# A change to a kernel

A Trainium2 kernel in raw Bass. Each change is traced through the code before it is run; then its result is given, and at the end why.

## The inputs

From the reference program:

~~~python
kernel_name = 'mk_rec_standalone_d1_rec_r8_31b990'
~~~

The reference program's inputs, by name, type and shape:

~~~text
r_numerical: float32 [512, 13]
r_cat_features: int32 [26, 512]
L0_rec_tables: float32 [26, 6250, 128]
L0_rec_w_wide: float32 [13, 1]
L0_rec_b_wide: float32 [1]
L0_rec_W1: float32 [3341, 256]
L0_rec_b1: float32 [256]
L0_rec_W2: float32 [256, 128]
L0_rec_b2: float32 [128]
L0_rec_W3: float32 [128, 1]
L0_rec_b3: float32 [1]
~~~

## The kernel

This version passes the check below.

~~~python
from contextlib import ExitStack
import concourse.bass as bass
from concourse import mybir
F32 = mybir.dt.float32
I32 = mybir.dt.int32
U32 = mybir.dt.uint32
ALU = mybir.AluOpType
ACT = mybir.ActivationFunctionType
P = 128
GROUP = 2
HALVES = 2
def build(nc, num, cat, tables, w_wide, b_wide, W1, b1, W2, b2, W3, b3, out):
    B, NUM = num.shape
    T, V, D = tables.shape
    H1, H2 = W2.shape
    CH = B // P
    STEPS = T // GROUP
    KH = H1 // P
    K0 = NUM + 1
    NW = H1 + D
    TILES = CH * GROUP
    CPH = CH // HALVES
    assert B == CH * P and D == P and T == STEPS * GROUP and H2 == P and T * CH <= P
    rows = tables.rearrange("t v d -> (t v) d")
    w1_rows = W1[NUM:NUM + T * D, :].rearrange("(t d) n -> d t n", d=D)
    ctx = ExitStack()
    with ctx:
        def sb(name, shape, dt=F32):
            return ctx.enter_context(nc.sbuf_tensor(name, shape, dt))
        def bank(name):
            return ctx.enter_context(nc.psum_tensor(name, [P, 512], F32))
        def sem(name):
            return ctx.enter_context(nc.semaphore(name))
        cat_sb = sb("cat_sb", [T * CH, P], I32)
        wrap = sb("wrap", [T * CH, P])
        wrapped = sb("wrapped", [T * CH, P])
        clamped = sb("clamped", [T * CH, P])
        base_i = sb("base_i", [P, T, CH], I32)
        base = sb("base", [P, T, CH])
        row_idx = sb("row_idx", [P, T * CH], I32)
        staged = sb("staged", [P, GROUP * CH], I32)
        ident = sb("ident", [P, P])
        w1 = sb("w1", [P, T, NW])
        w1_num = sb("w1_num", [K0, NW])
        w_wide_sb = sb("w_wide_sb", [K0, 1])
        w2 = sb("w2", [P, KH, H2])
        b2_sb = sb("b2_sb", [H2, 1])
        w3 = sb("w3", [H2, 1])
        b3_sb = sb("b3_sb", [P, 1])
        table_warm = sb("table_warm", [1, 1])
        num_sb = sb("num_sb", [P, CH, K0])
        num_t = sb("num_t", [K0, CH, P])
        wide = sb("wide", [P, CH])
        emb = sb("emb", [P, CH, GROUP, D])
        emb_t = sb("emb_t", [P, CH, GROUP, P])
        h1 = sb("h1", [P, CH, H1])
        h1_t = sb("h1_t", [P, CH, KH, P])
        h2_t = sb("h2_t", [H2, CH, P])
        logit = sb("logit", [P, CH])
        y = sb("y", [P, CH, D])
        acc = [bank(f"acc{c}") for c in range(CH)]
        turn = [bank(f"turn{i}") for i in range(2)]
        hid = bank("hid")
        deep = bank("deep")
        cat_loaded = sem("cat_loaded")
        num_loaded = sem("num_loaded")
        small_loaded = sem("small_loaded")
        w2_loaded = sem("w2_loaded")
        w1_loaded = sem("w1_loaded")
        consts = sem("consts")
        index_steps = sem("index_steps")
        index_turned = sem("index_turned")
        rows_ready = sem("rows_ready")
        padded = sem("padded")
        idents = sem("idents")
        num_turned = sem("num_turned")
        num_copied = sem("num_copied")
        wide_done = sem("wide_done")
        wide_ready = sem("wide_ready")
        staged_ready = [sem(f"staged_ready{h}") for h in range(HALVES)]
        slot_free = sem("slot_free")
        gathered = [sem(f"gathered{c}") for c in range(CH)]
        turned = [sem(f"turned{c}") for c in range(CH)]
        copied = [sem(f"copied{c}") for c in range(CH)]
        used = [sem(f"used{c}") for c in range(CH)]
        summed = sem("summed")
        h1_ready = sem("h1_ready")
        h1_turned = sem("h1_turned")
        h1_copied = sem("h1_copied")
        h2_done = sem("h2_done")
        h2_ready = sem("h2_ready")
        dnn_done = sem("dnn_done")
        logit_ready = sem("logit_ready")
        y_ready = sem("y_ready")
        stored = sem("stored")
        SMALL = 7
        W1_PARTS = 13
        block = ctx.enter_context(nc.Block())
        @block.sync
        def _(sp):
            sp.dma_start(cat_sb[:, :], cat.rearrange("t (c p) -> (t c) p", p=P)).then_inc(cat_loaded, 16)
            sp.wait_ge(padded, 3)
            sp.dma_start(num_sb[:, :, 0:NUM], num.rearrange("(c p) k -> p c k", p=P)).then_inc(num_loaded, 16)
            sp.dma_start(w1_num[0:NUM, 0:H1], W1[0:NUM, :]).then_inc(small_loaded, 16)
            sp.dma_start(w1_num[NUM:K0, 0:H1], b1.unsqueeze(0)).then_inc(small_loaded, 16)
            sp.dma_start(w_wide_sb[0:NUM, :], w_wide).then_inc(small_loaded, 16)
            sp.dma_start(w_wide_sb[NUM:K0, :], b_wide.unsqueeze(0)).then_inc(small_loaded, 16)
            sp.dma_start(b2_sb[:, :], b2.unsqueeze(1)).then_inc(small_loaded, 16)
            sp.dma_start(w3[:, :], W3).then_inc(small_loaded, 16)
            sp.dma_start(b3_sb[:, :], b3.partition_broadcast(P)).then_inc(small_loaded, 16)
            sp.dma_start(w2[:, :, :], W2.rearrange("(k p) n -> p k n", p=P)).then_inc(w2_loaded, 16)
            for c in range(CH):
                sp.wait_ge(y_ready, c + 1)
                sp.dma_start(out[c * P:(c + 1) * P, :], y[:, c, :]).then_inc(stored, 16)
            sp.wait_ge(stored, 16 * CH)
        @block.gpsimd
        def _(gp):
            nc.gpsimd.memset(ident[:, :], 0.0).then_inc(consts, 1)
            gp.wait_ge(consts, 1)
            nc.gpsimd.affine_select(out=ident[:, :], in_=ident[:, :], compare_op=ALU.not_equal, fill=1.0,
                                    base=0, pattern=[[-1, P]], channel_multiplier=1).then_inc(consts, 1)
            nc.gpsimd.iota(base_i[:, :, :], pattern=[[V, T], [0, CH]], base=0,
                           channel_multiplier=0).then_inc(consts, 1)
            def gathers(step, first=False):
                for c in range(CH):
                    half = c // CPH
                    if c % CPH == 0:
                        gp.wait_ge(staged_ready[half], step + 1)
                    if not first:
                        gp.wait_ge(turned[c], step)
                        gp.sem_inc(slot_free, 1)
                    for g in range(GROUP):
                        nc.gpsimd.indirect_dma_start(
                            emb[:, c, g, :], None, rows,
                            bass.IndirectOffsetOnAxis(ap=staged[:, c * GROUP + g:c * GROUP + g + 1], axis=0),
                        ).then_inc(gathered[c], 16)
            gathers(0, first=True)
            with gp.Fori(1, STEPS) as step:
                gathers(step)
        @block.tensor
        def _(pe):
            def turn_group(step, c, first=False):
                pe.wait_ge(gathered[c], 16 * GROUP * (step + 1))
                if c >= 2:
                    pe.wait_ge(copied[c - 2], step + 1)
                elif not first:
                    pe.wait_ge(copied[c + 2], step)
                for g in range(GROUP):
                    mm = nc.tensor.transpose(turn[c % 2][:, g * P:(g + 1) * P], emb[:, c, g, :], ident[:, :])
                mm.then_inc(turned[c], 1)
            def sum_group(step, c, last=False):
                pe.wait_ge(copied[c], step + 1)
                for g in range(GROUP):
                    mm = nc.tensor.matmul(acc[c][:, 0:NW], emb_t[:, c, g, :],
                                          w1[:, GROUP * step + g, :], start=False, stop=last and g == GROUP - 1)
                mm.then_inc(used[c], 1)
            pe.wait_ge(consts, 2)
            pe.wait_ge(index_steps, 3)
            nc.tensor.transpose(hid[:, 0:T * CH], clamped[:, :], ident[0:T * CH, 0:T * CH]).then_inc(index_turned, 1)
            pe.wait_ge(num_loaded, 16)
            for c in range(CH):
                mm = nc.tensor.transpose(deep[0:K0, c * P:(c + 1) * P], num_sb[:, c, :], ident[:, :])
            mm.then_inc(num_turned, 1)
            pe.wait_ge(num_copied, 1)
            pe.wait_ge(small_loaded, 16 * SMALL)
            for c in range(CH):
                nc.tensor.matmul(acc[c][:, 0:NW], num_t[:, c, :], w1_num[:, :], start=True, stop=False)
            for c in range(CH):
                mm = nc.tensor.matmul(turn[1][:, c:c + 1], num_t[:, c, :], w_wide_sb[:, :], start=True, stop=True)
            mm.then_inc(wide_done, 1)
            pe.wait_ge(wide_ready, 1)
            turn_group(0, 0, first=True)
            pe.wait_ge(idents, 1)
            pe.wait_ge(w1_loaded, 16 * W1_PARTS)
            def whole_step(step, first=False):
                for c in range(CH):
                    if c < CH - 1:
                        turn_group(step, c + 1, first=first)
                    else:
                        turn_group(step + 1, 0)
                    sum_group(step, c)
            whole_step(0, first=True)
            with pe.Fori(1, STEPS - 1) as step:
                whole_step(step)
            last = STEPS - 1
            def turn_h1(c):
                pe.wait_ge(h1_ready, c + 1)
                if c >= 1:
                    pe.wait_ge(h1_copied, c)
                for k in range(KH):
                    mm = nc.tensor.transpose(hid[:, k * P:(k + 1) * P], h1[:, c, k * P:(k + 1) * P], ident[:, :])
                mm.then_inc(h1_turned, 1)
            def layer2(c):
                pe.wait_ge(h1_copied, c + 1)
                if c == 0:
                    pe.wait_ge(w2_loaded, 16)
                if c >= 1:
                    pe.wait_ge(h2_ready, c)
                for k in range(KH):
                    mm = nc.tensor.matmul(deep[:, 0:P], w2[:, k, :], h1_t[:, c, k, :],
                                          start=(k == 0), stop=(k == KH - 1))
                mm.then_inc(h2_done, 1)
            def layer3(c):
                pe.wait_ge(h2_ready, c + 1)
                if c >= 1:
                    pe.wait_ge(logit_ready, c)
                nc.tensor.matmul(hid[:, 256 + c:257 + c], h2_t[:, c, :], w3[:, :],
                                 start=True, stop=True).then_inc(dnn_done, 1)
            for c in range(CH):
                if c < CH - 1:
                    turn_group(last, c + 1)
                sum_group(last, c, last=True)
                turn_h1(c)
                layer2(c)
                layer3(c)
        @block.vector
        def _(dve):
            nc.vector.memset(w1_num[:, H1:NW], 0.0).then_inc(padded, 1)
            nc.vector.memset(num_sb[:, :, NUM:K0], 1.0).then_inc(padded, 1)
            nc.vector.memset(b3_sb[:, :], 0.0).then_inc(padded, 1)
            dve.wait_ge(cat_loaded, 16)
            nc.vector.tensor_scalar(wrap[:, :], cat_sb[:, :], 0.0, float(V), ALU.is_lt, ALU.mult).then_inc(index_steps, 1)
            dve.wait_ge(index_steps, 1)
            nc.vector.tensor_tensor(wrapped[:, :], wrap[:, :], cat_sb[:, :], ALU.add).then_inc(index_steps, 1)
            dve.wait_ge(index_steps, 2)
            nc.vector.tensor_scalar(clamped[:, :], wrapped[:, :], 0.0, float(V - 1), ALU.max, ALU.min).then_inc(index_steps, 1)
            dve.wait_ge(consts, 3)
            nc.vector.tensor_copy(base[:, :, :], base_i[:, :, :]).then_inc(index_steps, 1)
            dve.wait_ge(index_steps, 4)
            dve.wait_ge(index_turned, 1)
            nc.vector.tensor_tensor(row_idx[:, :], hid[:, 0:T * CH], base[:, :, :].rearrange("p t c -> p (t c)"),
                                    ALU.add).then_inc(rows_ready, 1)
            dve.wait_ge(rows_ready, 1)
            by_step = row_idx[:, :].rearrange("p (s g c) -> p s c g", g=GROUP, c=CH)
            slots = staged[:, :].rearrange("p (c g) -> p c g", g=GROUP)
            def stage(step, half, first=False):
                if not first:
                    for c in range(half * CPH, (half + 1) * CPH):
                        dve.wait_ge(gathered[c], 16 * GROUP * step)
                src = row_idx[:, :].rearrange("p (s g c) -> p s c g", g=GROUP, c=CH)
                nc.vector.tensor_copy(slots[:, half * CPH:(half + 1) * CPH, :],
                                      src[:, bass.ds(step, 1), half * CPH:(half + 1) * CPH, :].squeeze(1)
                                      ).then_inc(staged_ready[half], 1)
            def copy_out(step, c, first=False):
                dve.wait_ge(turned[c], step + 1)
                if not first:
                    dve.wait_ge(used[c], step)
                nc.vector.tensor_copy(emb_t[:, c, :, :].rearrange("p g n -> p (g n)"),
                                      turn[c % 2][:, 0:GROUP * P]).then_inc(copied[c], 1)
            for half in range(HALVES):
                stage(0, half, first=True)
            dve.wait_ge(num_turned, 1)
            nc.vector.tensor_copy(num_t[:, :, :].rearrange("k c p -> k (c p)"), deep[0:K0, 0:CH * P]).then_inc(num_copied, 1)
            dve.wait_ge(wide_done, 1)
            nc.vector.tensor_scalar(wide[:, :], turn[1][:, 0:CH], 0.0, b3_sb[:, 0:1], ALU.max, ALU.add).then_inc(wide_ready, 1)
            for c in range(CH):
                copy_out(0, c, first=True)
                if c % CPH == CPH - 1:
                    stage(1, c // CPH)
            with dve.Fori(1, STEPS - 1) as step:
                for c in range(CH):
                    copy_out(step, c)
                    if c % CPH == CPH - 1:
                        stage(step + 1, c // CPH)
            last = STEPS - 1
            def tail(c):
                dve.wait_ge(used[c], STEPS)
                nc.vector.tensor_scalar(h1[:, c, :], acc[c][:, 0:H1], 0.0, None, ALU.max).then_inc(h1_ready, 1)
                dve.wait_ge(h1_turned, c + 1)
                nc.vector.tensor_copy(h1_t[:, c, :, :].rearrange("p k n -> p (k n)"), hid[:, 0:KH * P]).then_inc(h1_copied, 1)
                dve.wait_ge(h2_done, c + 1)
                nc.vector.tensor_scalar(h2_t[:, c, :], deep[:, 0:P], b2_sb[:, 0:1], 0.0, ALU.add, ALU.max).then_inc(h2_ready, 1)
                dve.wait_ge(dnn_done, c + 1)
                nc.vector.tensor_tensor(logit[:, c:c + 1], hid[:, 256 + c:257 + c], wide[:, c:c + 1], ALU.add).then_inc(logit_ready, 1)
            copy_out(last, 0)
            for c in range(CH):
                if c < CH - 1:
                    copy_out(last, c + 1)
                tail(c)
        @block.scalar
        def _(act):
            per = T // W1_PARTS
            for i in range(W1_PARTS):
                act.dma_start(w1[:, i * per:(i + 1) * per, 0:H1], w1_rows[:, i * per:(i + 1) * per, :]).then_inc(w1_loaded, 16)
            act.wait_ge(consts, 2)
            nc.scalar.activation(table_warm[:, :], ident[0:1, 0:1], ACT.Sigmoid)
            nc.scalar.activation(w1[:, :, H1:NW], ident[:, :].unsqueeze(1).broadcast_to([P, T, P]), ACT.Copy).then_inc(idents, 1)
            for c in range(CH):
                act.wait_ge(logit_ready, c + 1)
                nc.scalar.activation(y[:, c, :], acc[c][:, H1:NW], ACT.Sigmoid, bias=logit[:, c:c + 1]).then_inc(y_ready, 1)
_NAMES = ["r_numerical", "r_cat_features", "L0_rec_tables", "L0_rec_w_wide", "L0_rec_b_wide", "L0_rec_W1",
          "L0_rec_b1", "L0_rec_W2", "L0_rec_b2", "L0_rec_W3", "L0_rec_b3"]
def kernel(**inputs):
    import numpy as np
    import concourse.bacc as bacc
    from concourse import mybir
    from concourse.bass_utils import run_bass_kernel_spmd
    nc = bacc.Bacc("TRN2", target_bir_lowering=False, num_devices=1)
    arrays, args = {}, []
    for name in _NAMES:
        a = np.ascontiguousarray(inputs[name])
        arrays[f"in_{name}"] = a
        args.append(nc.dram_tensor(f"in_{name}", a.shape, mybir.dt.from_np(a.dtype), kind="ExternalInput").ap())
    shape = (inputs["r_numerical"].shape[0], inputs["L0_rec_tables"].shape[2])
    args.append(nc.dram_tensor("out", shape, mybir.dt.float32, kind="ExternalOutput").ap())
    build(nc, *args)
    result = run_bass_kernel_spmd(nc, [arrays], core_ids=[0])
    return result.results[0]["out"]
~~~

## The check

Each version is built for the chip and then run in the instruction-level simulator with its race detector on. The run must end, and the outputs must be finite and agree with the reference within bounds. A version can fail by a data race, a semaphore race, a deadlock, NaN or inf, wrong values, a read of memory that it has not written, or a refusal by the build. The simulator fills memory that was never written with NaN and refuses most reads of bytes that still belong to an earlier tile. The race detector takes semaphore waits and drains, with what follows from them, as order. Queue order serves between TensorE's matmuls and transposes, except in the row-tile case below; on another engine it does not order a compute instruction's write after an earlier compute instruction's read, whatever the distance. It also counts as data races, when nothing orders them, two engines on one PSUM bank and 32-partition quadrant, reads included; two matmuls from different row tiles of one tiling mode into one bank and quadrant; and two Pool instructions in which different Q7 cores both read or both write the same 16 partitions, the cores being counted from each operand's start partition. A wait on an engine's compute instruction covers its earlier compute instructions. Most reads of SBUF or PSUM bytes last written under another tensor's name are refused, padding included.

## Change 1, to the kernel above

~~~diff
--- before.py
+++ after.py
@@ -3,26 +3,22 @@
 from concourse import mybir
 F32 = mybir.dt.float32
 I32 = mybir.dt.int32
-U32 = mybir.dt.uint32
 ALU = mybir.AluOpType
 ACT = mybir.ActivationFunctionType
 P = 128
-GROUP = 2
-HALVES = 2
+PAIR = 2
 def build(nc, num, cat, tables, w_wide, b_wide, W1, b1, W2, b2, W3, b3, out):
     B, NUM = num.shape
     T, V, D = tables.shape
     H1, H2 = W2.shape
     CH = B // P
-    STEPS = T // GROUP
+    STEPS = T // PAIR
+    LAST = STEPS - 1
     KH = H1 // P
     K0 = NUM + 1
-    NW = H1 + D
-    TILES = CH * GROUP
-    CPH = CH // HALVES
-    assert B == CH * P and D == P and T == STEPS * GROUP and H2 == P and T * CH <= P
+    TABLE_DONE = 16 * CH
+    assert B == CH * P and D == P and T == STEPS * PAIR and H2 == P and KH == 2 and T * CH <= P
     rows = tables.rearrange("t v d -> (t v) d")
-    w1_rows = W1[NUM:NUM + T * D, :].rearrange("(t d) n -> d t n", d=D)
     ctx = ExitStack()
     with ctx:
         def sb(name, shape, dt=F32):
@@ -31,6 +27,10 @@
             return ctx.enter_context(nc.psum_tensor(name, [P, 512], F32))
         def sem(name):
             return ctx.enter_context(nc.semaphore(name))
+        def pair_of_sems(name):
+            return [sem(f"{name}{par}") for par in range(PAIR)]
+        def chunk(c):
+            return slice(c * P, (c + 1) * P)
         cat_sb = sb("cat_sb", [T * CH, P], I32)
         wrap = sb("wrap", [T * CH, P])
         wrapped = sb("wrapped", [T * CH, P])
@@ -38,256 +38,339 @@
         base_i = sb("base_i", [P, T, CH], I32)
         base = sb("base", [P, T, CH])
         row_idx = sb("row_idx", [P, T * CH], I32)
-        staged = sb("staged", [P, GROUP * CH], I32)
+        staged = sb("staged", [P, PAIR, CH], I32)
         ident = sb("ident", [P, P])
-        w1 = sb("w1", [P, T, NW])
-        w1_num = sb("w1_num", [K0, NW])
+        w1 = sb("w1", [P, PAIR, H1])
+        w1_num = sb("w1_num", [NUM, H1])
+        vec_rows = sb("vec_rows", [KH + 2, P])
+        vec_cols = sb("vec_cols", [P, KH + 2])
+        b1_col, b2_col, w3_col = vec_cols[:, 0:KH], vec_cols[:, KH:KH + 1], vec_cols[:, KH + 1:KH + 2]
         w_wide_sb = sb("w_wide_sb", [K0, 1])
         w2 = sb("w2", [P, KH, H2])
-        b2_sb = sb("b2_sb", [H2, 1])
-        w3 = sb("w3", [H2, 1])
         b3_sb = sb("b3_sb", [P, 1])
         table_warm = sb("table_warm", [1, 1])
         num_sb = sb("num_sb", [P, CH, K0])
-        num_t = sb("num_t", [K0, CH, P])
+        num_t = sb("num_t", [K0, B])
         wide = sb("wide", [P, CH])
-        emb = sb("emb", [P, CH, GROUP, D])
-        emb_t = sb("emb_t", [P, CH, GROUP, P])
-        h1 = sb("h1", [P, CH, H1])
-        h1_t = sb("h1_t", [P, CH, KH, P])
-        h2_t = sb("h2_t", [H2, CH, P])
+        emb = sb("emb", [P, PAIR, CH, D])
+        emb_t = sb("emb_t", [P, PAIR, B])
+        emb_sum = sb("emb_sum", [P, B])
+        h1 = sb("h1", [P, KH, B])
+        h2 = sb("h2", [H2, B])
         logit = sb("logit", [P, CH])
         y = sb("y", [P, CH, D])
-        acc = [bank(f"acc{c}") for c in range(CH)]
-        turn = [bank(f"turn{i}") for i in range(2)]
-        hid = bank("hid")
+        first_layer = [bank(f"first_layer{k}") for k in range(KH)]
+        turn = [bank(f"turn{par}") for par in range(PAIR)]
         deep = bank("deep")
+        sum_turned = [bank(f"sum_turned{i}") for i in range(2)]
+        scalars = bank("scalars")
         cat_loaded = sem("cat_loaded")
         num_loaded = sem("num_loaded")
         small_loaded = sem("small_loaded")
-        w2_loaded = sem("w2_loaded")
-        w1_loaded = sem("w1_loaded")
-        consts = sem("consts")
+        w1_loaded = pair_of_sems("w1_loaded")
+        ident_steps = sem("ident_steps")
+        base_ready = sem("base_ready")
+        ones_ready = sem("ones_ready")
+        vecs_ready = sem("vecs_ready")
         index_steps = sem("index_steps")
         index_turned = sem("index_turned")
         rows_ready = sem("rows_ready")
-        padded = sem("padded")
-        idents = sem("idents")
+        staged_ready = pair_of_sems("staged_ready")
         num_turned = sem("num_turned")
         num_copied = sem("num_copied")
-        wide_done = sem("wide_done")
+        scalars_done = sem("scalars_done")
         wide_ready = sem("wide_ready")
-        staged_ready = [sem(f"staged_ready{h}") for h in range(HALVES)]
         slot_free = sem("slot_free")
-        gathered = [sem(f"gathered{c}") for c in range(CH)]
-        turned = [sem(f"turned{c}") for c in range(CH)]
-        copied = [sem(f"copied{c}") for c in range(CH)]
-        used = [sem(f"used{c}") for c in range(CH)]
-        summed = sem("summed")
-        h1_ready = sem("h1_ready")
-        h1_turned = sem("h1_turned")
-        h1_copied = sem("h1_copied")
+        gathered = pair_of_sems("gathered")
+        turned = pair_of_sems("turned")
+        copied = pair_of_sems("copied")
+        added = pair_of_sems("added")
+        used = pair_of_sems("used")
+        tail_gathered = [sem(f"tail_gathered{c}") for c in range(CH)]
+        tail_turned = sem("tail_turned")
+        tail_copied = sem("tail_copied")
+        tail_added = sem("tail_added")
+        h1_done = sem("h1_done")
+        h1_low_ready = sem("h1_low_ready")
+        h1_high_ready = sem("h1_high_ready")
         h2_done = sem("h2_done")
         h2_ready = sem("h2_ready")
         dnn_done = sem("dnn_done")
         logit_ready = sem("logit_ready")
+        sum_done = sem("sum_done")
         y_ready = sem("y_ready")
         stored = sem("stored")
-        SMALL = 7
-        W1_PARTS = 13
+        SMALL = 8
         block = ctx.enter_context(nc.Block())
         @block.sync
         def _(sp):
             sp.dma_start(cat_sb[:, :], cat.rearrange("t (c p) -> (t c) p", p=P)).then_inc(cat_loaded, 16)
-            sp.wait_ge(padded, 3)
-            sp.dma_start(num_sb[:, :, 0:NUM], num.rearrange("(c p) k -> p c k", p=P)).then_inc(num_loaded, 16)
-            sp.dma_start(w1_num[0:NUM, 0:H1], W1[0:NUM, :]).then_inc(small_loaded, 16)
-            sp.dma_start(w1_num[NUM:K0, 0:H1], b1.unsqueeze(0)).then_inc(small_loaded, 16)
-            sp.dma_start(w_wide_sb[0:NUM, :], w_wide).then_inc(small_loaded, 16)
-            sp.dma_start(w_wide_sb[NUM:K0, :], b_wide.unsqueeze(0)).then_inc(small_loaded, 16)
-            sp.dma_start(b2_sb[:, :], b2.unsqueeze(1)).then_inc(small_loaded, 16)
-            sp.dma_start(w3[:, :], W3).then_inc(small_loaded, 16)
-            sp.dma_start(b3_sb[:, :], b3.partition_broadcast(P)).then_inc(small_loaded, 16)
-            sp.dma_start(w2[:, :, :], W2.rearrange("(k p) n -> p k n", p=P)).then_inc(w2_loaded, 16)
+            def load_w1(step, par, first=False):
+                if not first:
+                    sp.wait_ge(used[par], step)
+                sp.dma_start(w1[:, par, :], W1[bass.ds(NUM + (step * PAIR + par) * D, D), :]
+                             ).then_inc(w1_loaded[par], 16)
+            for par in range(PAIR):
+                load_w1(0, par, first=True)
+            with sp.Fori(1, STEPS) as step:
+                for par in range(PAIR):
+                    load_w1(step, par)
             for c in range(CH):
                 sp.wait_ge(y_ready, c + 1)
-                sp.dma_start(out[c * P:(c + 1) * P, :], y[:, c, :]).then_inc(stored, 16)
+                sp.dma_start(out[chunk(c), :], y[:, c, :]).then_inc(stored, 16)
             sp.wait_ge(stored, 16 * CH)
         @block.gpsimd
         def _(gp):
-            nc.gpsimd.memset(ident[:, :], 0.0).then_inc(consts, 1)
-            gp.wait_ge(consts, 1)
+            nc.gpsimd.memset(ident[:, :], 0.0).then_inc(ident_steps, 1)
+            gp.wait_ge(ident_steps, 1)
             nc.gpsimd.affine_select(out=ident[:, :], in_=ident[:, :], compare_op=ALU.not_equal, fill=1.0,
-                                    base=0, pattern=[[-1, P]], channel_multiplier=1).then_inc(consts, 1)
+                                    base=0, pattern=[[-1, P]], channel_multiplier=1).then_inc(ident_steps, 1)
             nc.gpsimd.iota(base_i[:, :, :], pattern=[[V, T], [0, CH]], base=0,
-                           channel_multiplier=0).then_inc(consts, 1)
-            def gathers(step, first=False):
+                           channel_multiplier=0).then_inc(base_ready, 1)
+            def gather(step, par, first=False, tail=False):
+                if first:
+                    gp.wait_ge(staged_ready[0], 1)
+                else:
+                    gp.wait_ge(staged_ready[par], step + 1 - par)
+                if not first:
+                    gp.wait_ge(turned[par], step)
+                    gp.sem_inc(slot_free, 1)
                 for c in range(CH):
-                    half = c // CPH
-                    if c % CPH == 0:
-                        gp.wait_ge(staged_ready[half], step + 1)
-                    if not first:
-                        gp.wait_ge(turned[c], step)
-                        gp.sem_inc(slot_free, 1)
-                    for g in range(GROUP):
-                        nc.gpsimd.indirect_dma_start(
-                            emb[:, c, g, :], None, rows,
-                            bass.IndirectOffsetOnAxis(ap=staged[:, c * GROUP + g:c * GROUP + g + 1], axis=0),
-                        ).then_inc(gathered[c], 16)
-            gathers(0, first=True)
-            with gp.Fori(1, STEPS) as step:
-                gathers(step)
+                    nc.gpsimd.indirect_dma_start(
+                        emb[:, par, c, :], None, rows,
+                        bass.IndirectOffsetOnAxis(ap=staged[:, par, c:c + 1], axis=0),
+                    ).then_inc(tail_gathered[c] if tail else gathered[par], 16)
+            for par in range(PAIR):
+                gather(0, par, first=True)
+            with gp.Fori(1, LAST) as step:
+                for par in range(PAIR):
+                    gather(step, par)
+            gather(LAST, 0)
+            gather(LAST, 1, tail=True)
         @block.tensor
         def _(pe):
-            def turn_group(step, c, first=False):
-                pe.wait_ge(gathered[c], 16 * GROUP * (step + 1))
-                if c >= 2:
-                    pe.wait_ge(copied[c - 2], step + 1)
-                elif not first:
-                    pe.wait_ge(copied[c + 2], step)
-                for g in range(GROUP):
-                    mm = nc.tensor.transpose(turn[c % 2][:, g * P:(g + 1) * P], emb[:, c, g, :], ident[:, :])
-                mm.then_inc(turned[c], 1)
-            def sum_group(step, c, last=False):
-                pe.wait_ge(copied[c], step + 1)
-                for g in range(GROUP):
-                    mm = nc.tensor.matmul(acc[c][:, 0:NW], emb_t[:, c, g, :],
-                                          w1[:, GROUP * step + g, :], start=False, stop=last and g == GROUP - 1)
-                mm.then_inc(used[c], 1)
-            pe.wait_ge(consts, 2)
+            pe.wait_ge(ident_steps, 2)
             pe.wait_ge(index_steps, 3)
-            nc.tensor.transpose(hid[:, 0:T * CH], clamped[:, :], ident[0:T * CH, 0:T * CH]).then_inc(index_turned, 1)
+            nc.tensor.transpose(sum_turned[0][:, 0:T * CH], clamped[:, :],
+                                ident[0:T * CH, 0:T * CH]).then_inc(index_turned, 1)
             pe.wait_ge(num_loaded, 16)
+            pe.wait_ge(ones_ready, 1)
             for c in range(CH):
-                mm = nc.tensor.transpose(deep[0:K0, c * P:(c + 1) * P], num_sb[:, c, :], ident[:, :])
+                mm = nc.tensor.transpose(deep[0:K0, chunk(c)], num_sb[:, c, :], ident[:, :])
             mm.then_inc(num_turned, 1)
             pe.wait_ge(num_copied, 1)
             pe.wait_ge(small_loaded, 16 * SMALL)
+            for k in range(KH):
+                nc.tensor.matmul(first_layer[k][:, :], w1_num[:, chunk(k)], num_t[0:NUM, :], start=True, stop=True)
             for c in range(CH):
-                nc.tensor.matmul(acc[c][:, 0:NW], num_t[:, c, :], w1_num[:, :], start=True, stop=False)
-            for c in range(CH):
-                mm = nc.tensor.matmul(turn[1][:, c:c + 1], num_t[:, c, :], w_wide_sb[:, :], start=True, stop=True)
-            mm.then_inc(wide_done, 1)
-            pe.wait_ge(wide_ready, 1)
-            turn_group(0, 0, first=True)
-            pe.wait_ge(idents, 1)
-            pe.wait_ge(w1_loaded, 16 * W1_PARTS)
-            def whole_step(step, first=False):
+                nc.tensor.matmul(scalars[:, CH + c:CH + c + 1], num_t[:, chunk(c)], w_wide_sb[:, :],
+                                 start=True, stop=True)
+            nc.tensor.transpose(scalars[:, 2 * CH:2 * CH + KH + 2], vec_rows[:, :], ident[0:KH + 2, 0:KH + 2]
+                                ).then_inc(scalars_done, 1)
+            def turn_table(step, par, first=False):
+                pe.wait_ge(gathered[par], TABLE_DONE * (step + 1))
+                if not first:
+                    pe.wait_ge(added[par], step)
                 for c in range(CH):
-                    if c < CH - 1:
-                        turn_group(step, c + 1, first=first)
-                    else:
-                        turn_group(step + 1, 0)
-                    sum_group(step, c)
-            whole_step(0, first=True)
-            with pe.Fori(1, STEPS - 1) as step:
-                whole_step(step)
-            last = STEPS - 1
-            def turn_h1(c):
-                pe.wait_ge(h1_ready, c + 1)
-                if c >= 1:
-                    pe.wait_ge(h1_copied, c)
+                    mm = nc.tensor.transpose(turn[par][:, chunk(c)], emb[:, par, c, :], ident[:, :])
+                mm.then_inc(turned[par], 1)
+            def sum_table(step, par):
+                pe.wait_ge(w1_loaded[par], 16 * (step + 1))
+                pe.wait_ge(copied[par], step + 1)
                 for k in range(KH):
-                    mm = nc.tensor.transpose(hid[:, k * P:(k + 1) * P], h1[:, c, k * P:(k + 1) * P], ident[:, :])
-                mm.then_inc(h1_turned, 1)
+                    mm = nc.tensor.matmul(first_layer[k][:, :], w1[:, par, chunk(k)], emb_t[:, par, :],
+                                          start=False, stop=False, skip_group_check=True)
+                mm.then_inc(used[par], 1)
+            turn_table(0, 0, first=True)
+            turn_table(0, 1, first=True)
+            sum_table(0, 0)
+            turn_table(1, 0)
+            sum_table(0, 1)
+            with pe.Fori(1, LAST) as step:
+                turn_table(step, 1)
+                sum_table(step, 0)
+                turn_table(step + 1, 0)
+                sum_table(step, 1)
+            def turn_chunk(c):
+                pe.wait_ge(tail_gathered[c], 16)
+                if c < 2:
+                    pe.wait_ge(added[(c + 1) % 2], LAST + c)
+                else:
+                    pe.wait_ge(tail_added, c - 1)
+                nc.tensor.transpose(turn[(c + 1) % 2][:, 0:P], emb[:, 1, c, :], ident[:, :]).then_inc(tail_turned, 1)
+            def sum_chunk(c):
+                if c == 0:
+                    pe.wait_ge(w1_loaded[1], 16 * STEPS)
+                else:
+                    pe.wait_ge(h1_low_ready, c)
+                    pe.wait_ge(h1_high_ready, c)
+                pe.wait_ge(tail_copied, c + 1)
+                for k in range(KH):
+                    mm = nc.tensor.matmul(first_layer[k][:, chunk(c)], w1[:, 1, chunk(k)], emb_t[:, 1, chunk(c)],
+                                          start=False, stop=False, skip_group_check=True)
+                mm.then_inc(h1_done, 1)
             def layer2(c):
-                pe.wait_ge(h1_copied, c + 1)
-                if c == 0:
-                    pe.wait_ge(w2_loaded, 16)
+                pe.wait_ge(h1_low_ready, c + 1)
+                pe.wait_ge(h1_high_ready, c + 1)
                 if c >= 1:
                     pe.wait_ge(h2_ready, c)
                 for k in range(KH):
-                    mm = nc.tensor.matmul(deep[:, 0:P], w2[:, k, :], h1_t[:, c, k, :],
+                    mm = nc.tensor.matmul(deep[:, chunk(c)], w2[:, k, :], h1[:, k, chunk(c)],
                                           start=(k == 0), stop=(k == KH - 1))
                 mm.then_inc(h2_done, 1)
             def layer3(c):
                 pe.wait_ge(h2_ready, c + 1)
-                if c >= 1:
+                if c == 0:
+                    pe.wait_ge(vecs_ready, 1)
+                else:
                     pe.wait_ge(logit_ready, c)
-                nc.tensor.matmul(hid[:, 256 + c:257 + c], h2_t[:, c, :], w3[:, :],
-                                 start=True, stop=True).then_inc(dnn_done, 1)
-            for c in range(CH):
-                if c < CH - 1:
-                    turn_group(last, c + 1)
-                sum_group(last, c, last=True)
-                turn_h1(c)
+                nc.tensor.matmul(scalars[:, c:c + 1], h2[:, chunk(c)], w3_col, start=True, stop=True
+                                 ).then_inc(dnn_done, 1)
+            def turn_sum(c):
+                pe.wait_ge(tail_added, c + 1)
+                if c >= 2:
+                    pe.wait_ge(y_ready, c - 1)
+                nc.tensor.transpose(sum_turned[c % 2][:, 0:P], emb_sum[:, chunk(c)], ident[:, :]).then_inc(sum_done, 1)
+            sum_table(LAST, 0)
+            turn_chunk(0)
+            sum_chunk(0)
+            for c in range(CH - 1):
+                turn_chunk(c + 1)
                 layer2(c)
+                sum_chunk(c + 1)
                 layer3(c)
+                turn_sum(c)
+            turn_sum(CH - 1)
+            layer2(CH - 1)
+            layer3(CH - 1)
         @block.vector
         def _(dve):
-            nc.vector.memset(w1_num[:, H1:NW], 0.0).then_inc(padded, 1)
-            nc.vector.memset(num_sb[:, :, NUM:K0], 1.0).then_inc(padded, 1)
-            nc.vector.memset(b3_sb[:, :], 0.0).then_inc(padded, 1)
+            nc.vector.memset(num_sb[:, :, NUM:K0], 1.0).then_inc(ones_ready, 1)
             dve.wait_ge(cat_loaded, 16)
-            nc.vector.tensor_scalar(wrap[:, :], cat_sb[:, :], 0.0, float(V), ALU.is_lt, ALU.mult).then_inc(index_steps, 1)
+            nc.vector.tensor_scalar(wrap[:, :], cat_sb[:, :], 0.0, float(V), ALU.is_lt, ALU.mult
+                                    ).then_inc(index_steps, 1)
             dve.wait_ge(index_steps, 1)
             nc.vector.tensor_tensor(wrapped[:, :], wrap[:, :], cat_sb[:, :], ALU.add).then_inc(index_steps, 1)
             dve.wait_ge(index_steps, 2)
-            nc.vector.tensor_scalar(clamped[:, :], wrapped[:, :], 0.0, float(V - 1), ALU.max, ALU.min).then_inc(index_steps, 1)
-            dve.wait_ge(consts, 3)
+            nc.vector.tensor_scalar(clamped[:, :], wrapped[:, :], 0.0, float(V - 1), ALU.max, ALU.min
+                                    ).then_inc(index_steps, 1)
+            dve.wait_ge(base_ready, 1)
             nc.vector.tensor_copy(base[:, :, :], base_i[:, :, :]).then_inc(index_steps, 1)
             dve.wait_ge(index_steps, 4)
             dve.wait_ge(index_turned, 1)
-            nc.vector.tensor_tensor(row_idx[:, :], hid[:, 0:T * CH], base[:, :, :].rearrange("p t c -> p (t c)"),
-                                    ALU.add).then_inc(rows_ready, 1)
-            dve.wait_ge(rows_ready, 1)
-            by_step = row_idx[:, :].rearrange("p (s g c) -> p s c g", g=GROUP, c=CH)
-            slots = staged[:, :].rearrange("p (c g) -> p c g", g=GROUP)
-            def stage(step, half, first=False):
-                if not first:
-                    for c in range(half * CPH, (half + 1) * CPH):
-                        dve.wait_ge(gathered[c], 16 * GROUP * step)
-                src = row_idx[:, :].rearrange("p (s g c) -> p s c g", g=GROUP, c=CH)
-                nc.vector.tensor_copy(slots[:, half * CPH:(half + 1) * CPH, :],
-                                      src[:, bass.ds(step, 1), half * CPH:(half + 1) * CPH, :].squeeze(1)
-                                      ).then_inc(staged_ready[half], 1)
-            def copy_out(step, c, first=False):
-                dve.wait_ge(turned[c], step + 1)
-                if not first:
-                    dve.wait_ge(used[c], step)
-                nc.vector.tensor_copy(emb_t[:, c, :, :].rearrange("p g n -> p (g n)"),
-                                      turn[c % 2][:, 0:GROUP * P]).then_inc(copied[c], 1)
-            for half in range(HALVES):
-                stage(0, half, first=True)
+            nc.vector.tensor_tensor(staged[:, :, :].rearrange("p t c -> p (t c)"), sum_turned[0][:, 0:PAIR * CH],
+                                    base[:, 0:PAIR, :].rearrange("p t c -> p (t c)"), ALU.add
+                                    ).then_inc(staged_ready[0], 1)
+            nc.vector.tensor_tensor(row_idx[:, :], sum_turned[0][:, 0:T * CH],
+                                    base[:, :, :].rearrange("p t c -> p (t c)"), ALU.add).then_inc(rows_ready, 1)
+            def stage(step, par, first=False):
+                if first:
+                    dve.wait_ge(rows_ready, 1)
+                dve.wait_ge(gathered[par], TABLE_DONE * step)
+                nc.vector.tensor_copy(staged[:, par, :], row_idx[:, bass.ds((step * PAIR + par) * CH, CH)]
+                                      ).then_inc(staged_ready[par], 1)
+            def add_table(step, par, first=False):
+                dve.wait_ge(copied[par], step + 1)
+                if first:
+                    nc.vector.tensor_copy(emb_sum[:, :], turn[par][:, :]).then_inc(added[par], 1)
+                    return
+                dve.wait_ge(added[1 - par], step + par)
+                nc.vector.tensor_tensor(emb_sum[:, :], turn[par][:, :], emb_sum[:, :], ALU.add
+                                        ).then_inc(added[par], 1)
             dve.wait_ge(num_turned, 1)
-            nc.vector.tensor_copy(num_t[:, :, :].rearrange("k c p -> k (c p)"), deep[0:K0, 0:CH * P]).then_inc(num_copied, 1)
-            dve.wait_ge(wide_done, 1)
-            nc.vector.tensor_scalar(wide[:, :], turn[1][:, 0:CH], 0.0, b3_sb[:, 0:1], ALU.max, ALU.add).then_inc(wide_ready, 1)
-            for c in range(CH):
-                copy_out(0, c, first=True)
-                if c % CPH == CPH - 1:
-                    stage(1, c // CPH)
-            with dve.Fori(1, STEPS - 1) as step:
-                for c in range(CH):
-                    copy_out(step, c)
-                    if c % CPH == CPH - 1:
-                        stage(step + 1, c // CPH)
-            last = STEPS - 1
-            def tail(c):
-                dve.wait_ge(used[c], STEPS)
-                nc.vector.tensor_scalar(h1[:, c, :], acc[c][:, 0:H1], 0.0, None, ALU.max).then_inc(h1_ready, 1)
-                dve.wait_ge(h1_turned, c + 1)
-                nc.vector.tensor_copy(h1_t[:, c, :, :].rearrange("p k n -> p (k n)"), hid[:, 0:KH * P]).then_inc(h1_copied, 1)
+            nc.vector.tensor_copy(num_t[:, :], deep[0:K0, :]).then_inc(num_copied, 1)
+            dve.wait_ge(scalars_done, 1)
+            dve.wait_ge(small_loaded, 16 * SMALL)
+            nc.vector.tensor_scalar(wide[:, :], scalars[:, CH:2 * CH], 0.0, b3_sb[:, 0:1], ALU.max, ALU.add
+                                    ).then_inc(wide_ready, 1)
+            nc.vector.tensor_copy(vec_cols[:, :], scalars[:, 2 * CH:2 * CH + KH + 2]).then_inc(vecs_ready, 1)
+            for par in range(PAIR):
+                stage(1, par, first=True)
+                add_table(0, par, first=(par == 0))
+            with dve.Fori(1, LAST) as step:
+                for par in range(PAIR):
+                    stage(step + 1, par)
+                    add_table(step, par)
+            add_table(LAST, 0)
+            def add_chunk(c):
+                dve.wait_ge(tail_copied, c + 1)
+                if c == 0:
+                    dve.wait_ge(added[0], STEPS)
+                nc.vector.tensor_tensor(emb_sum[:, chunk(c)], turn[(c + 1) % 2][:, 0:P], emb_sum[:, chunk(c)], ALU.add
+                                        ).then_inc(tail_added, 1)
+            def relu_h1_high(c):
+                dve.wait_ge(h1_done, c + 1)
+                if c == 0:
+                    dve.wait_ge(vecs_ready, 1)
+                nc.vector.tensor_scalar(h1[:, 1, chunk(c)], first_layer[1][:, chunk(c)], b1_col[:, 1:2], 0.0,
+                                        ALU.add, ALU.max).then_inc(h1_high_ready, 1)
+            def relu_h2(c):
                 dve.wait_ge(h2_done, c + 1)
-                nc.vector.tensor_scalar(h2_t[:, c, :], deep[:, 0:P], b2_sb[:, 0:1], 0.0, ALU.add, ALU.max).then_inc(h2_ready, 1)
+                nc.vector.tensor_scalar(h2[:, chunk(c)], deep[:, chunk(c)], b2_col, 0.0, ALU.add, ALU.max
+                                        ).then_inc(h2_ready, 1)
+            def add_wide(c):
                 dve.wait_ge(dnn_done, c + 1)
-                nc.vector.tensor_tensor(logit[:, c:c + 1], hid[:, 256 + c:257 + c], wide[:, c:c + 1], ALU.add).then_inc(logit_ready, 1)
-            copy_out(last, 0)
-            for c in range(CH):
-                if c < CH - 1:
-                    copy_out(last, c + 1)
-                tail(c)
+                if c == 0:
+                    dve.wait_ge(wide_ready, 1)
+                nc.vector.tensor_tensor(logit[:, c:c + 1], scalars[:, c:c + 1], wide[:, c:c + 1], ALU.add
+                                        ).then_inc(logit_ready, 1)
+            add_chunk(0)
+            relu_h1_high(0)
+            for c in range(CH - 1):
+                add_chunk(c + 1)
+                relu_h2(c)
+                relu_h1_high(c + 1)
+                add_wide(c)
+            relu_h2(CH - 1)
+            add_wide(CH - 1)
         @block.scalar
         def _(act):
-            per = T // W1_PARTS
-            for i in range(W1_PARTS):
-                act.dma_start(w1[:, i * per:(i + 1) * per, 0:H1], w1_rows[:, i * per:(i + 1) * per, :]).then_inc(w1_loaded, 16)
-            act.wait_ge(consts, 2)
+            act.wait_ge(ones_ready, 1)
+            act.dma_start(num_sb[:, :, 0:NUM], num.rearrange("(c p) k -> p c k", p=P)).then_inc(num_loaded, 16)
+            act.dma_start(w1_num[:, :], W1[0:NUM, :]).then_inc(small_loaded, 16)
+            act.dma_start(w_wide_sb[0:NUM, :], w_wide).then_inc(small_loaded, 16)
+            act.dma_start(w_wide_sb[NUM:K0, :], b_wide.unsqueeze(0)).then_inc(small_loaded, 16)
+            act.dma_start(b3_sb[:, :], b3.partition_broadcast(P)).then_inc(small_loaded, 16)
+            act.dma_start(vec_rows[0:KH, :], b1.rearrange("(k p) -> k p", p=P)).then_inc(small_loaded, 16)
+            act.dma_start(vec_rows[KH:KH + 1, :], b2.unsqueeze(0)).then_inc(small_loaded, 16)
+            act.dma_start(vec_rows[KH + 1:KH + 2, :], W3.rearrange("p a -> a p")).then_inc(small_loaded, 16)
+            act.dma_start(w2[:, :, :], W2.rearrange("(k p) n -> p k n", p=P)).then_inc(small_loaded, 16)
+            act.wait_ge(ident_steps, 2)
             nc.scalar.activation(table_warm[:, :], ident[0:1, 0:1], ACT.Sigmoid)
-            nc.scalar.activation(w1[:, :, H1:NW], ident[:, :].unsqueeze(1).broadcast_to([P, T, P]), ACT.Copy).then_inc(idents, 1)
-            for c in range(CH):
+            def copy_table(step, par, first=False):
+                act.wait_ge(turned[par], step + 1)
+                if not first:
+                    act.wait_ge(used[par], step)
+                nc.scalar.copy(emb_t[:, par, :], turn[par][:, :]).then_inc(copied[par], 1)
+            for par in range(PAIR):
+                copy_table(0, par, first=True)
+            with act.Fori(1, LAST) as step:
+                for par in range(PAIR):
+                    copy_table(step, par)
+            copy_table(LAST, 0)
+            def copy_chunk(c):
+                act.wait_ge(tail_turned, c + 1)
+                if c == 0:
+                    act.wait_ge(used[1], LAST)
+                nc.scalar.copy(emb_t[:, 1, chunk(c)], turn[(c + 1) % 2][:, 0:P]).then_inc(tail_copied, 1)
+            def relu_h1_low(c):
+                act.wait_ge(h1_done, c + 1)
+                if c == 0:
+                    act.wait_ge(vecs_ready, 1)
+                nc.scalar.activation(h1[:, 0, chunk(c)], first_layer[0][:, chunk(c)], ACT.Relu,
+                                     bias=b1_col[:, 0:1]).then_inc(h1_low_ready, 1)
+            def squash(c):
+                act.wait_ge(sum_done, c + 1)
                 act.wait_ge(logit_ready, c + 1)
-                nc.scalar.activation(y[:, c, :], acc[c][:, H1:NW], ACT.Sigmoid, bias=logit[:, c:c + 1]).then_inc(y_ready, 1)
+                nc.scalar.activation(y[:, c, :], sum_turned[c % 2][:, 0:P], ACT.Sigmoid,
+                                     bias=logit[:, c:c + 1]).then_inc(y_ready, 1)
+            copy_chunk(0)
+            relu_h1_low(0)
+            for c in range(CH - 1):
+                copy_chunk(c + 1)
+                relu_h1_low(c + 1)
+                squash(c)
+            squash(CH - 1)
 _NAMES = ["r_numerical", "r_cat_features", "L0_rec_tables", "L0_rec_w_wide", "L0_rec_b_wide", "L0_rec_W1",
           "L0_rec_b1", "L0_rec_W2", "L0_rec_b2", "L0_rec_W3", "L0_rec_b3"]
 def kernel(**inputs):
~~~

### Trace

1. Hunks, in order.
 - Constants: `GROUP`/`HALVES` become `PAIR = 2`. The loads imply T=26, CH=4, B=512, H1=256, KH=2, NUM=13, K0=14, so STEPS=13, LAST=12, TABLE_DONE=64.
 - Buffers: w1 shrinks to two table slots, and h1, emb_t and emb_sum are feature-major. vec_rows and vec_cols are new.
 - PSUM: first_layer x2, turn x2, deep, sum_turned x2, scalars.
 - Semaphores are renamed, most in pairs by `par`, with tail ones per chunk.
 - SP streams w1; Pool gathers one table at a time.
 - TensorE, VectorE and ScalarE get new main loops and a chunked tail. ScalarE issues the small loads.

2. Space. The banks number 2+2+1+2+1 = 8, each [P,512] fp32 = 2 KiB, which is exactly the PSUM. SBUF falls, since w1 goes from 26×384 to 2×256 words per partition.

3. Small loads. `SMALL = 8`: w1_num, w_wide, b_wide, b3, b1, b2, W3 and w2 make eight, and both waits ask for the whole total of 128. TensorE waits on it before w1_num, w_wide_sb and vec_rows, which also covers w2. VectorE waits on it before b3_sb. The dropped b3 memset is not missed, because the broadcast load fills all 128 partitions. vec_rows has 4 rows (two of b1, then b2 and W3), all loaded; `W3.rearrange("p a -> a p")` still steps one element. The column of ones is waited on by `pe.wait_ge(ones_ready, 1)`.

4. Index path. clamped, [104,128], is turned into `sum_turned[0][:, 0:104]`. VectorE adds base into staged (tables 0 and 1) and into row_idx, each with one PSUM input. Columns are t*CH+c, so `(step * PAIR + par) * CH` picks table 2·step+par. The largest slice is 100..104, inside row_idx.

5. Can a gather read a stale or early index? staged_ready[0] goes to 1 on the initial write; both first gathers wait on that. stage(1,0) makes it 2, and stage(1,1) makes staged_ready[1] 1. gather(1,0) asks 2 and gather(1,1) asks 1. At step 12 the demands are 13 and 12, against 1+12 and 12 increments. stage(s,par) overwrites after `dve.wait_ge(gathered[par], TABLE_DONE * step)`, the full count of every gather issued so far. No later gather of that par can already be adding, since it needs this stage. So the warning of the Trainium skill's page on DMA about two transfers sharing a semaphore is met by waiting for totals. The last par-1 gathers use `tail_gathered[c]`, one each.

6. emb reuse. gather(s,par) waits turned[par] ≥ s. Calls of turn_table for par 0: 0, 1, then 2..12, thirteen; for par 1: 0, then 1..11, twelve. gather(12,1) needs 12, which is reached.

7. w1 slots. load_w1(s,par) waits `used[par]` ≥ s; sum_table(s,par) waits w1_loaded[par] ≥ 16(s+1). The final par-1 load needs used[1] ≥ 12, given by steps 0..11, and `sum_chunk(0)` waits 16·13. The source ends at row 13+25·128+128 = 3341 = NUM+T·D, in bounds.

8. turn banks, with three engines on them. TensorE writes turn[par]; ScalarE copies after turned; VectorE adds after copied; TensorE rewrites after added[par] ≥ step. That is a chain, so ScalarE and VectorE never read one bank together. The skill's page on PSUM counts read against read as a collision, and `dve.wait_ge(copied[par], step + 1)` is the line that prevents it.

9. emb_sum read-modify-write: add(0,0) copies; add(0,1) waits added[0] ≥ 1; add(1,0) waits added[1] ≥ 1; add(12,0) waits added[1] ≥ 12. Each add follows the last one's completion. emb_t[par] is rewritten only after used[par] ≥ step.

10. Main loop for a cycle. After sum_table(0,1), TensorE at step 1 needs gathered[1] ≥ 128 and added[1] ≥ 1. VectorE did stage(1,1) then add(0,1), so both come. sum_table(1,0) needs copied[0] ≥ 2, and ScalarE needs turned[0] ≥ 2 and used[0] ≥ 1: met. turn_table(2,0) needs added[0] ≥ 2, and VectorE reaches it after stage(2,0), which needs only gathered[0] ≥ 128. Step 11 ends with turn_table(12,0) and sum_table(11,1). No cycle.

11. Accumulation. The number matmul covers all 512 columns of each first_layer bank with start=True; all later ones have start=False, so they add where the bits are set. No other start=True touches these banks. The groups after it never set stop and carry `skip_group_check=True`; the skill says the last-matmul flag has no hardware effect.

12. Tail, turn reuse. turn_chunk(0) writes turn[1] after added[1] ≥ 12; turn_chunk(1) writes turn[0] after added[0] ≥ 13, which add_table(12,0) gives. Chunks 2 and 3 wait tail_added ≥ 1 and 2, each covering the copy and the add of the same bank. copy_chunk(0) waits used[1] ≥ 12 before emb_t[:,1]. add_chunk(0) waits added[0] ≥ 13.

13. Does sum_chunk(c+1) write first_layer while a relu reads it? It waits h1_low_ready and h1_high_ready ≥ c+1 first. The two relus read different banks. `deep` is guarded by h2_ready, scalars by vecs_ready and then logit_ready, and sum_turned by `y_ready` ≥ c-1. turn_sum(0) into the old index bank comes after num_copied, a VectorE instruction later than the row_idx read. layer3's start=True clears bits only, and vec_cols is already copied out.

14. Tail for a cycle. At c=0: turn 1, layer2(0) needs low 1 and high 1, available. sum 1 needs tail_copied 2; ScalarE is past relu_low(0). layer3(0) needs relu_h2(0), before which VectorE has add_chunk(1), fed by the same copy. At c=1: layer2(1) needs low 2 and high 2, then sum 2 needs tail_copied 3, behind squash(0), which needs sum_done 1 and logit 1, both issued earlier. At c=2 the pattern repeats; turn_sum(2) needs y_ready 1. The end: turn_sum(3) needs y_ready 2 (squash 1) and tail_added 4, then layer2(3), layer3(3), squash(3). It drains.

15. Values. h1 = relu(sum + b1), with b1 by partition in `b1_col[:, k]`. h2 uses b2_col, and w3_col is waited on through vecs_ready. wide is relu plus b3 as before. y is the sigmoid of the turned-back embedding sum plus logit. All 26 tables enter both sums: 13 for par 0, 12 plus four chunks for par 1.

16. Weighing. No fault was found. The riskiest access is the double reading of turn[par], closed by the copied wait before each add and the added wait before each transpose. What remains is the builder's view of the register-offset load of W1 and of the unstopped groups, which the printed lines do not settle. The forecast is a pass.

Verdict before the run: it passes the check (chance of passing: 88 in 100).

### Result

The version passed the check.

## Why change 1 passed

A near version failed with a data race:

~~~text
PsumBankConflict: PSUM bank conflict (core 0): DVE READ(scalars) and the earlier PE WRITE(scalars) both use PSUM bank 6, partitions 0-31, and nothing orders them: the earlier instruction is PE instruction #12 and engine DVE is only synchronized with PE instructions through #11.
Prior Instruction I-217 :  PE Matmult out=[dt.float32@scalars_set+8:[[512, 128], [1, 4]]] in=[dt.float32@ident_set:[[128, 4], [1, 4]], dt.float32@vec_rows_set:[[128, 4], [1, 128]]] start_tensor_calc=True stop_tensor_calc=True is_transpose=True tile_size=(32, 128) tile_position=(0, 0)  update:S[vecs_turned]++1
[cut]
~~~

From that version to this one (the hunks that bear on the fault; 10 others are left out):

~~~diff
--- before.py
+++ after.py
@@ -72,5 +72,4 @@
         base_ready = sem("base_ready")
         ones_ready = sem("ones_ready")
-        vecs_turned = sem("vecs_turned")
         vecs_ready = sem("vecs_ready")
         index_steps = sem("index_steps")
@@ -80,5 +79,5 @@
         num_turned = sem("num_turned")
         num_copied = sem("num_copied")
-        wide_done = sem("wide_done")
+        scalars_done = sem("scalars_done")
         wide_ready = sem("wide_ready")
         slot_free = sem("slot_free")
@@ -163,15 +162,13 @@
             pe.wait_ge(small_loaded, 16 * SMALL)
             for k in range(KH):
-                nc.tensor.matmul(first_layer[k][:, :], w1_num[:, chunk(k)], num_t[0:NUM, :], start=True, stop=False)
+                nc.tensor.matmul(first_layer[k][:, :], w1_num[:, chunk(k)], num_t[0:NUM, :], start=True, stop=True)
             for c in range(CH):
-                mm = nc.tensor.matmul(scalars[:, CH + c:CH + c + 1], num_t[:, chunk(c)], w_wide_sb[:, :],
-                                      start=True, stop=True)
-            mm.then_inc(wide_done, 1)
+                nc.tensor.matmul(scalars[:, CH + c:CH + c + 1], num_t[:, chunk(c)], w_wide_sb[:, :],
+                                 start=True, stop=True)
             nc.tensor.transpose(scalars[:, 2 * CH:2 * CH + KH + 2], vec_rows[:, :], ident[0:KH + 2, 0:KH + 2]
-                                ).then_inc(vecs_turned, 1)
+                                ).then_inc(scalars_done, 1)
             def turn_table(step, par, first=False):
                 pe.wait_ge(gathered[par], TABLE_DONE * (step + 1))
                 if not first:
-                    pe.wait_ge(copied[par], step)
                     pe.wait_ge(added[par], step)
                 for c in range(CH):
@@ -271,9 +280,8 @@
             dve.wait_ge(num_turned, 1)
             nc.vector.tensor_copy(num_t[:, :], deep[0:K0, :]).then_inc(num_copied, 1)
-            dve.wait_ge(wide_done, 1)
+            dve.wait_ge(scalars_done, 1)
             dve.wait_ge(small_loaded, 16 * SMALL)
             nc.vector.tensor_scalar(wide[:, :], scalars[:, CH:2 * CH], 0.0, b3_sb[:, 0:1], ALU.max, ALU.add
                                     ).then_inc(wide_ready, 1)
-            dve.wait_ge(vecs_turned, 1)
             nc.vector.tensor_copy(vec_cols[:, :], scalars[:, 2 * CH:2 * CH + KH + 2]).then_inc(vecs_ready, 1)
             for par in range(PAIR):
~~~

The easy place to break is the bank `scalars`. TensorE writes the four wide columns, `CH + c`, and then transposes `vec_rows` into columns `2 * CH` onward of the same bank, while VectorE reads `scalars[:, CH:2 * CH]` for `wide`.

In the near version the last wide matmul incremented `wide_done`, and VectorE read after that alone. The transpose had its own semaphore, `vecs_turned`, awaited only after the `wide` read. The message names this: the earlier write is PE #12, it updates `vecs_turned`, and DVE is synchronized only through #11. The count agrees: one index transpose, four number transposes, two first-layer matmuls and four wide matmuls make 11.

Columns 4 to 7 and 8 to 11 do not overlap, but the stated check counts two engines on one PSUM bank and quadrant as a race. The Trainium skill's page on PSUM likewise says disjoint columns of a bank still collide.

The passing version puts the only increment, `scalars_done`, on the transpose, and `dve.wait_ge(scalars_done, 1)` precedes both VectorE reads. A wait on an engine's compute instruction covers its earlier compute instructions, so the wide matmuls are ordered too. The next write to the bank, `layer3(0)`, waits `vecs_ready`. The collision on a chip was not run.

The trace in hindsight. The forecast was right. Steps 8, 12 and 13 decided it by pairing banks across engines. Step 13 says `scalars` is guarded "by vecs_ready and then logit_ready", which covers only later writes; it never tested the first `wide` read against the transpose, the pair the near version failed on.

Step 1 is false in "most in pairs by `par`": seven names are pairs and 28 are single. "tail ones per chunk" holds only for `tail_gathered`; `tail_turned`, `tail_copied` and `tail_added` are single. Its "The loads imply" does not reach NUM=13, which the printed input shapes give and on which step 7's 3341 rests; T=26 and CH=4 do follow.

The pass settles step 16's two doubts: the builder accepts the register-offset load of W1 and the unstopped groups.

To carry over. When several TensorE outputs are packed into one PSUM bank, check that the first read by another engine waits on every write to that bank and quadrant that does not itself wait for the read, not merely on the writes to the columns it reads.
